# Edge phase: building the node one-hots (edgeN, edgeB) on ScalarE from a squared distance instead of edgeN on VectorE with an equality test

A Trainium2 kernel in raw Bass, reviewed for correctness before it was run.

## The reference

~~~python
import numpy as np
import jax
import jax.numpy as jnp
def _softmax(x, axis=-1):
    return jax.nn.softmax(x, axis=axis)
def _gelu(x):
    return jax.nn.gelu(x, approximate=True)
def _silu(x):
    return jax.nn.silu(x)
def _sigmoid(x):
    return jax.nn.sigmoid(x)
def _layernorm(x, axis=-1, eps=1e-05):
    m = jnp.mean(x, axis=axis, keepdims=True)
    v = jnp.var(x, axis=axis, keepdims=True)
    return (x - m) / jnp.sqrt(v + eps)
def _scatter_add(tgt, idx, src, axis=0):
    return tgt.at[idx].add(src)
def _segment_sum(src, seg, n):
    return jax.ops.segment_sum(src, seg, n)
kernel_name = 'mk_gnn_resnorm_d2_gnn_r8_77a32c'
def setup_inputs(seed: int=0):
    np.random.seed(seed)
    _w = jnp.asarray
    def _rec_inputs():
        import jax
        import jax.numpy as jnp
        _gk = jax.random.key(seed)
        x = -0.000202 + 1 * jax.random.normal(jax.random.fold_in(_gk, 1), (6250, 128), jnp.float32)
        src = jax.random.randint(jax.random.fold_in(_gk, 2), (200000,), 0, 6250, jnp.int32)
        dst = jax.random.randint(jax.random.fold_in(_gk, 3), (200000,), 0, 6250, jnp.int32)
        _o = jnp.argsort(dst, stable=True)
        src = src[_o]
        dst = dst[_o]
        edge_attr_128 = -4.21973e-05 + 0.999841 * jax.random.normal(jax.random.fold_in(_gk, 11), (200000, 128), jnp.float32)
        return (x, src, dst, edge_attr_128)
    x, src, dst, edge_attr_128 = _rec_inputs()
    def _L0_gnn_setup():
        import jax, jax.numpy as jnp
        import numpy as np
        HIDDEN = 128
        N_NODES = 6250
        N_EDGES = 75000
        EPS = 1e-05
        def _linear_params(key, fan_in, fan_out):
            kw, kb = jax.random.split(key)
            bound = 1.0 / np.sqrt(fan_in)
            W = jax.random.uniform(kw, (fan_in, fan_out), jnp.float32, -bound, bound)
            b = jax.random.uniform(kb, (fan_out,), jnp.float32, -bound, bound)
            return (W, b)
        def _mlp2(x, W1, b1, W2, b2):
            h = jax.nn.silu(x @ W1 + b1)
            return h @ W2 + b2
        def _layernorm(x, gamma, beta):
            mu = jnp.mean(x, axis=-1, keepdims=True)
            var = jnp.mean(jnp.square(x - mu), axis=-1, keepdims=True)
            return (x - mu) * jax.lax.rsqrt(var + EPS) * gamma + beta
        key = jax.random.key(seed)
        ks = jax.random.split(key, 8)
        h_node = jax.random.normal(ks[0], (N_NODES, HIDDEN), jnp.float32)
        h_edge = jax.random.normal(ks[1], (N_EDGES, HIDDEN), jnp.float32)
        edge_index = jax.random.randint(ks[2], (2, N_EDGES), 0, N_NODES, jnp.int64 if jax.config.jax_enable_x64 else jnp.int32)
        msg_W1, msg_b1 = _linear_params(ks[3], 3 * HIDDEN, HIDDEN)
        msg_W2, msg_b2 = _linear_params(ks[4], HIDDEN, HIDDEN)
        upd_W1, upd_b1 = _linear_params(ks[5], 2 * HIDDEN, HIDDEN)
        upd_W2, upd_b2 = _linear_params(ks[6], HIDDEN, HIDDEN)
        ln_gamma = jnp.ones((HIDDEN,), jnp.float32)
        ln_beta = jnp.zeros((HIDDEN,), jnp.float32)
        return {'h_node': h_node, 'h_edge': h_edge, 'edge_index': edge_index, 'msg_W1': msg_W1, 'msg_b1': msg_b1, 'msg_W2': msg_W2, 'msg_b2': msg_b2, 'upd_W1': upd_W1, 'upd_b1': upd_b1, 'upd_W2': upd_W2, 'upd_b2': upd_b2, 'ln_gamma': ln_gamma, 'ln_beta': ln_beta}
    _L0_gnn_all = _L0_gnn_setup()
    _L0_gnn_in = {k: v for k, v in _L0_gnn_all.items() if k in ('msg_W1', 'msg_b1', 'msg_W2', 'msg_b2', 'upd_W1', 'upd_b1', 'upd_W2', 'upd_b2', 'ln_gamma', 'ln_beta')}
    del _L0_gnn_all
    def _L1_gnn_setup():
        import jax, jax.numpy as jnp
        import numpy as np
        N_NODES = 6250
        N_EDGES = 100000
        D = 128
        key = jax.random.key(seed)
        k1, k2, k3, k4 = jax.random.split(key, 4)
        node_feat = jax.random.normal(k1, (N_NODES, D), dtype=jnp.float32)
        edge_index = jax.random.randint(k2, (2, N_EDGES), 0, N_NODES, dtype=jnp.int32)
        W1 = jax.random.normal(k3, (2 * D, D), dtype=jnp.float32) * (1.0 / np.sqrt(2 * D))
        b1 = jnp.zeros((D,), dtype=jnp.float32)
        W2 = jax.random.normal(k4, (D, D), dtype=jnp.float32) * (1.0 / np.sqrt(D))
        b2 = jnp.zeros((D,), dtype=jnp.float32)
        return {'node_feat': node_feat, 'edge_index': edge_index, 'W1': W1, 'b1': b1, 'W2': W2, 'b2': b2}
    _L1_gnn_all = _L1_gnn_setup()
    _L1_gnn_in = {k: v for k, v in _L1_gnn_all.items() if k in ('W1', 'b1', 'W2', 'b2')}
    del _L1_gnn_all
    return {'x': x, 'src': src, 'dst': dst, 'edge_attr_128': edge_attr_128, 'L0_gnn_msg_W1': _L0_gnn_in['msg_W1'], 'L0_gnn_msg_b1': _L0_gnn_in['msg_b1'], 'L0_gnn_msg_W2': _L0_gnn_in['msg_W2'], 'L0_gnn_msg_b2': _L0_gnn_in['msg_b2'], 'L0_gnn_upd_W1': _L0_gnn_in['upd_W1'], 'L0_gnn_upd_b1': _L0_gnn_in['upd_b1'], 'L0_gnn_upd_W2': _L0_gnn_in['upd_W2'], 'L0_gnn_upd_b2': _L0_gnn_in['upd_b2'], 'L0_gnn_ln_gamma': _L0_gnn_in['ln_gamma'], 'L0_gnn_ln_beta': _L0_gnn_in['ln_beta'], 'L1_gnn_W1': _L1_gnn_in['W1'], 'L1_gnn_b1': _L1_gnn_in['b1'], 'L1_gnn_W2': _L1_gnn_in['W2'], 'L1_gnn_b2': _L1_gnn_in['b2']}
def reference(x, src, dst, edge_attr_128, L0_gnn_msg_W1, L0_gnn_msg_b1, L0_gnn_msg_W2, L0_gnn_msg_b2, L0_gnn_upd_W1, L0_gnn_upd_b1, L0_gnn_upd_W2, L0_gnn_upd_b2, L0_gnn_ln_gamma, L0_gnn_ln_beta, L1_gnn_W1, L1_gnn_b1, L1_gnn_W2, L1_gnn_b2):
    import jax
    import jax.numpy as jnp
    def _L0_gnn_ref(h_node, h_edge, edge_index, msg_W1, msg_b1, msg_W2, msg_b2, upd_W1, upd_b1, upd_W2, upd_b2, ln_gamma, ln_beta):
        import jax, jax.numpy as jnp
        import numpy as np
        HIDDEN = 128
        N_NODES = 6250
        N_EDGES = 75000
        EPS = 1e-05
        def _linear_params(key, fan_in, fan_out):
            kw, kb = jax.random.split(key)
            bound = 1.0 / np.sqrt(fan_in)
            W = jax.random.uniform(kw, (fan_in, fan_out), jnp.float32, -bound, bound)
            b = jax.random.uniform(kb, (fan_out,), jnp.float32, -bound, bound)
            return (W, b)
        def _mlp2(x, W1, b1, W2, b2):
            h = jax.nn.silu(x @ W1 + b1)
            return h @ W2 + b2
        def _layernorm(x, gamma, beta):
            mu = jnp.mean(x, axis=-1, keepdims=True)
            var = jnp.mean(jnp.square(x - mu), axis=-1, keepdims=True)
            return (x - mu) * jax.lax.rsqrt(var + EPS) * gamma + beta
        src, dst = (edge_index[0], edge_index[1])
        m_in = jnp.concatenate([h_node[src], h_node[dst], h_edge], axis=-1)
        m = _mlp2(m_in, msg_W1, msg_b1, msg_W2, msg_b2)
        agg = jax.ops.segment_sum(m, dst, num_segments=h_node.shape[0])
        h_new = _mlp2(jnp.concatenate([h_node, agg], axis=-1), upd_W1, upd_b1, upd_W2, upd_b2)
        return _layernorm(h_node + h_new, ln_gamma, ln_beta)
    def _L1_gnn_ref(node_feat, edge_index, W1, b1, W2, b2):
        import jax, jax.numpy as jnp
        import numpy as np
        N_NODES = 6250
        N_EDGES = 100000
        D = 128
        src, dst = (edge_index[0], edge_index[1])
        n = node_feat.shape[0]
        msgs = node_feat[src]
        agg = jax.ops.segment_sum(msgs, dst, num_segments=n)
        deg = jax.ops.segment_sum(jnp.ones_like(dst, dtype=node_feat.dtype), dst, num_segments=n)
        agg = agg / jnp.maximum(deg, 1.0)[:, None]
        h = jnp.concatenate([node_feat, agg], axis=-1)
        h = jax.nn.relu(h @ W1 + b1)
        h = jax.nn.relu(h @ W2 + b2)
        return h
    edge_index = jnp.stack([src, dst])
    x = _layernorm(x + _L0_gnn_ref(x, edge_attr_128, edge_index, L0_gnn_msg_W1, L0_gnn_msg_b1, L0_gnn_msg_W2, L0_gnn_msg_b2, L0_gnn_upd_W1, L0_gnn_upd_b1, L0_gnn_upd_W2, L0_gnn_upd_b2, L0_gnn_ln_gamma, L0_gnn_ln_beta), axis=-1)
    x = _layernorm(x + _L1_gnn_ref(x, edge_index, L1_gnn_W1, L1_gnn_b1, L1_gnn_W2, L1_gnn_b2), axis=-1)
    return x
_drawn_inputs = setup_inputs
def setup_inputs(seed=0):
    import zlib
    import numpy as np
    out = dict(_drawn_inputs(seed))
    spreads = {'L0_gnn_ln_gamma': (1.0, 0.2),
     'L0_gnn_ln_beta': (0.0, 0.1),
     'L1_gnn_b1': (0.0, 0.1),
     'L1_gnn_b2': (0.0, 0.1)}
    factors = {'L0_gnn_upd_b1': 8.0}
    for name, (base, spread) in spreads.items():
        noise = np.random.default_rng([zlib.crc32(name.encode()), seed]).standard_normal(out[name].shape)
        drawn = base * np.exp(spread * noise) if base else spread * noise
        out[name] = jnp.asarray(drawn.astype(out[name].dtype))
    for name, factor in factors.items():
        out[name] = (out[name] * factor).astype(out[name].dtype)
    return out
~~~

## The kernel before

This version passed the check below.

Parts that the change does not touch are left out, as marked.

~~~python
import numpy as np
import concourse.bass as bass
from concourse import mybir
from contextlib import ExitStack
F32, BF16, F16, I32 = mybir.dt.float32, mybir.dt.bfloat16, mybir.dt.float16, mybir.dt.int32
ALU = mybir.AluOpType
ACT = mybir.ActivationFunctionType
AX = mybir.AxisListType
N_NODES, N_EDGES, D = 6250, 200000, 128
P = 128
QT, GQ = 4, 7
GT = QT * GQ
GE = GT * P
GROUPS = -(-N_EDGES // GE)
TILES = GROUPS * GT
QUADS = GROUPS * GQ
EP = TILES * P
NB = -(-N_NODES // P)
NP_ = NB * P
NW = NP_ + P
SPREAD = -(-(EP - N_EDGES) // (NP_ - N_NODES))
W0 = 20
WIN = [(0, 10), (2, 10), (5, 12), (8, 12)]
AB = 25
A2 = 2 * AB
ROFF = [A2 * sum(w for _, w in WIN[:j]) for j in range(QT)]
RCOLS = ROFF[-1] + A2 * WIN[-1][1]
GW = 120
QW = 32
WN = 40
LR, LC = 3, 44
KR = 5
NLO = [max(0, 16 * q - 10) for q in range(GQ)]
KQ = 3 * QW
CQ, RE = 2, 3
CE = CQ * QT * P
UB, LAST_B = 4, 46
SLACK = 40
U_LEN = 9
VB, RA, RT, LEAD = 14, 4, 6, 4
NQ = -(-(-(-N_EDGES // P)) // QT)
FULL = -(-N_EDGES // P)
LASTQ = P - W0
CLEARED = 96
CH = 7
CHUNKS = NB // CH
CN = CH * P
HN = CN // 2
SW = D + 1
SWP = 132
EPS = 1e-5
SKIP = 8192
# ... lines 53 to 76 left out
UNITS = plan_units()
VISITS = plan_visits(UNITS)
LAST_UNITS = [(lo, min(lo + UB, NB)) for lo in range(0, NB, UB)]
# ... lines 80 to 85 left out
LAST_AT = plan_last()
L_LEN = 8
ENDQ = LAST_AT[-1] + L_LEN + 1
UNIT_AT = {s0 + k: (u, k) for u, (lo, hi, s0) in enumerate(UNITS) for k in range(-4, U_LEN + 1)}
VISIT_AT = {s: i for i, (s, d, lo, hi) in enumerate(VISITS)}
LAST_VISIT = [max(i for i, (s, d, b0, b1) in enumerate(VISITS) if 112 * d - SLACK < P * hi) for lo, hi in LAST_UNITS]
# ... lines 92 to 102 left out
SLOT, BEFORE, ROUND = plan_slots()
# ... lines 104 to 116 left out
CHANGE = changes_of_sums()
def bass_gnn_two_layers(nc, x_nm, xT, eT, src_pt, dst_pt, src_row, dst_row, dst_first, dst_last,
                        mW1, mb1, mW2, mb2, uW1, ub1, uW2, ub2, gamma, beta, W1, b1, W2, b2, out,
                        force_general=False):
    def dram(name, shape, dt):
        return nc.dram_tensor(name, shape, dt).ap()
# ... lines 123 to 131 left out
    with ExitStack() as top:
        def sem(name, ctx=top):
            return ctx.enter_context(nc.semaphore(name))
        def sb(name, shape, dt=F32, ctx=top):
            return ctx.enter_context(nc.sbuf_tensor(name, shape, dt))
# ... lines 137 to 174 left out
def run_parts(nc, builders, prefixes, sem, v):
    parts = []
    for build, prefix in zip(builders, prefixes):
        with ExitStack() as ctx:
            parts.append(build(nc, ctx, sem, lambda n, s, d=F32: ctx.enter_context(nc.sbuf_tensor(prefix + n, s, d)), v))
# ... lines 180 to 202 left out
def build_prepare(nc, ctx, sem, sb, v):
# ... lines 204 to 212 left out
    RP, RQ = 98, 4
    RC = RQ * QT * P
# ... lines 215 to 224 left out
    PR, QR = 4, 4
# ... lines 226 to 230 left out
    ps_p, ps_q = ([ctx.enter_context(nc.psum_tensor(f"ps_{n}{i}", [P, 8, D], F32)) for i in range(2)] for n in "pq")
# ... lines 232 to 276 left out
    def gpsimd(pool):
# ... lines 278 to 294 left out
        for t, (w0, w) in zip(iotaK, WIN):
            n = A2 * w // KR
            pool.iota(t[:, :, 0:n], [[n, KR], [1, n]], base=w0, **wide).then_inc(made, 1)
        pool.wait_ge(made, 11)
        for m in (ident, identb):
            pool.affine_select(out=m[:], in_=m[:], compare_op=ALU.not_equal, fill=1.0, base=0,
                               pattern=[[-1, P]], channel_multiplier=1).then_inc(made, 1)
        pool.wait_ge(s_in, 16)
        for i in range(PR):
            pool.wait_ge(st_p[i], 16 * len(range(i, CHUNKS, PR)))
# ... lines 305 to 335 left out
    def scalar(act):
# ... lines 337 to 341 left out
        act.dma_start(F1_i[:], firsts[0:TILES].rearrange("(a t) -> a t", a=1)).then_inc(t_in, 16)
        act.dma_start(v["src_i"][0][:], v["src_pt"][:, 0:GT]).then_inc(s_in, 16)
        def copy_p(c):
            act.wait_ge(p_mm, c + 1)
            if c >= PR:
                act.wait_ge(st_p[c % PR], 16 * (c // PR))
            nc.scalar.activation(Pst[c % PR][:], ps_p[c % 2][:, 0:CH, :], ACT.Copy).then_inc(p_out, 1)
        def first_part(c):
            act.wait_ge(qf_out, c + 1)
            if c >= QR:
                act.wait_ge(st_q[c % QR], 16 * (c // QR))
            nc.scalar.activation(Qst[c % QR][:, :, 0, :], qf[c % 2][:], ACT.Copy).then_inc(q1_out, 1)
        def second_part(c):
            act.wait_ge(r_out, c + 1)
            nc.scalar.activation(Qst[c % QR][:, :, 1, :], qr[c % 2][:], ACT.Copy).then_inc(q2_out, 1)
        copy_p(0)
        first_part(0)
# ... lines 359 to 368 left out
        act.wait_ge(wt, 1)
        nc.scalar.activation(mw2T[:], ps_p[1][:, 0, :], ACT.Copy).then_inc(wt, 1)
        act.wait_ge(wt, 3)
        nc.scalar.activation(v["wagg"][:], ps_p[1][:, 1, :], ACT.Copy)
        nc.scalar.activation(v["bagg"][:], ps_p[1][0:1, 2, :], ACT.Copy).then_inc(weights_ready, 1)
    def vector(dve):
        n = [0]
# ... lines 376 to 379 left out
        V = nc.vector
        def checks():
# ... lines 382 to 390 left out
            F = F_i[:, 0:GT]
# ... lines 392 to 433 left out
        for i in range(CHUNKS + 2):
            if i == 2:
                checks()
            if i < CHUNKS:
# ... lines 438 to 440 left out
                V.tensor_tensor(qf[i % 2][:], ps_q[i % 2][:, 0:CH, :],
                                b1bc[:].unsqueeze(1).broadcast_to([P, CH, D]), ALU.add).then_inc(qf_out, 1)
            if 1 <= i <= CHUNKS:
                c = i - 1
# ... lines 445 to 454 left out
    def settled(eng):
        eng.wait_ge(made, 13)
        eng.wait_ge(s_in, 16)
        eng.wait_ge(flag_ready, 1)
        eng.wait_ge(weights_ready, 1)
# ... lines 460 to 465 left out
def build_edges(nc, ctx, sem, sb, v):
# ... lines 467 to 473 left out
    ps_pre = [ctx.enter_context(nc.psum_tensor(f"ps_pre{k}", [P, QT * D], F32)) for k in range(2)]
    ps_cnt = ctx.enter_context(nc.psum_tensor("ps_cnt", [P, 2, 512], F32))
    ps_sum = ctx.enter_context(nc.psum_tensor("ps_sum", [P, 512], F32))
    ps_l1 = [ctx.enter_context(nc.psum_tensor(f"ps_l1{k}", [P, 512], F32)) for k in range(2)]
    ps_u = ctx.enter_context(nc.psum_tensor("ps_u", [P, 512], F32))
    l1_mm = sem("l1_mm")
    u_xT_in, u_hidden, u_silu, u_out, u_scaled, u_skip, u_sum, u_sd, u_rs, u_x1, u_hi, u_lo, u_tr, u_xT = (
        sem(f"un_{n}") for n in ("xT_in", "hidden", "silu", "out", "scaled", "skip", "sum", "sd", "rs", "x1", "hi", "lo",
                                 "tr", "xT"))
    u_dv, x1_out, x1T_out = sem("un_parts"), sem("x1_out"), sem("x1T_out")
    either = iter((l1_mm, u_xT_in, u_hidden, u_silu, u_out, u_scaled, u_skip, u_sum, u_sd, u_rs, u_x1, u_hi, u_lo, u_tr, u_xT,
                   u_dv, x1_out, x1T_out))
    with ExitStack() as shared:
        gen = general_path(nc, shared, lambda n: next(either), lambda n, s, d=F32: shared.enter_context(nc.sbuf_tensor(n, s, d)),
# ... lines 488 to 492 left out
    x_u = sb("x_u", [P, UB, D])
    xT1_u = sb("xT1_u", [P, UB * P])
    st_u = sb("st_u", [P, UB, 6])
    mv_u = [sb(f"mv_u{k}", [P, UB, 2]) for k in range(2)]
    sd_u = [sb(f"sd_u{k}", [P, UB]) for k in range(2)]
    rs_u = [sb(f"rs_u{k}", [P, UB]) for k in range(2)]
    shift_u = sb("shift_u", [P, UB])
    dg = sb("dg", [P, UB])
    st_l, mv_l = sb("st_l", [P, UB, 6]), [sb(f"mv_l{k}", [P, UB, 2]) for k in range(2)]
    sd_l, rs_l, shift_l = ([sb(f"{n}_l{k}", [P, UB]) for k in range(2)] for n in ("sd", "rs", "shift"))
    A_v = [sb(f"A_v{r}", [P, VB * P], BF16) for r in range(RA)]
    dst_i = [v["dst_i0"], sb("dst_i1", [P, GT], I32)]
    first_i = [v["first_i0"], sb("first_i1", [P, GT], I32)]
    nodeE = [sb(f"nodeE{k}", [KQ, QT * P], BF16) for k in range(2)]
    Qw = [sb(f"Qw{k}", [KQ, GQ, D], BF16) for k in range(2)]
    rel_g = [sb(f"rel_g{k}", [P, GT]) for k in range(2)]
    rel_q = sb("rel_q", [P, GT])
    blk_i, low_i = sb("blk_i", [P, GT], I32), sb("low_i", [P, GT], I32)
    key = [sb(f"key{k}", [P, GT]) for k in range(2)]
    low = [sb(f"low{k}", [P, GT]) for k in range(2)]
    edgeN = [sb(f"edgeN{k}", [P, QT, WN]) for k in range(2)]
    edgeB = [sb(f"edgeB{k}", [P, QT, WN], BF16) for k in range(2)]
    edgeL = [sb(f"edgeL{k}", [P, QT, LR * LC], BF16) for k in range(2)]
    edgeK = [sb(f"edgeK{k}", [P, RCOLS], BF16) for k in range(2)]
    pre = [sb(f"pre{k}", [P, QT * D]) for k in range(2)]
    h = [sb(f"h{k}", [P, QT, D]) for k in range(2)]
    counts = [sb(f"counts{k}", [P, A2, P], BF16) for k in range(2)]
    carry = [sb(f"carry{k}", [P, A2], BF16) for k in range(2)]
    A_v += [edgeK[k][:, 0:VB * P] for k in range(2)]
    xT_l, x_l = [gath[:, i, :] for i in range(3)], [gath[:, 3 + i, :] for i in range(3)]
    hT_l, z_l = pre, [t[:, 0:UB * D] for t in eT_c]
    ps_h, ps_y = ps_pre, [ps_cnt[:, k, :] for k in range(2)]
    w1, w2, b1_sb, b2bc = v["w1"], v["w2"], v["b1_sb"], v["b2bc"]
    zrow, onesb = v["zrow"], v["onesb"]
    e_in, i_in, r_in = v["e_in"], v["i_in"], v["r_in"]
    s_in = [sem(f"s_in{k}") for k in range(2)]
    q_in = [sem(f"q_in{k}") for k in range(2)]
    c_out = [sem(f"c_out{k}") for k in range(2)]
    prepared = sem("prepared")
    nodes = sem("nodes")
    onehots = sem("onehots")
    pre_mm, cnt_mm, sum_mm = sem("pre_mm"), sem("cnt_mm"), sem("sum_mm")
    pre_add, silu, cnt_copy = sem("pre_add"), sem("silu"), sem("cnt_copy")
    carried = sem("carried")
    changed = sem("sums_changed")
    dv = sem("key_parts")
    a_in = [sem(f"av_in{r}") for r in range(RT)]
    l_xT_in, l_x_in, l_out = ([sem(f"l_{n}{i}") for i in range(3)] for n in ("xT_in", "x_in", "out"))
    l_mean, l_hidden, l_relu, l_y, l_z, l_var, l_sd, l_rs, l_norm, l_dv = (
        sem(f"l_{n}") for n in ("mean", "hidden", "relu", "y", "z", "var", "sd", "rs", "norm", "parts"))
    dg_io, dg_ready = sem("dg_io"), sem("dg_ready")
    def unit_at(s, k):
        u, j = UNIT_AT.get(s, (None, None))
        return u if j == k else None
    def columns(u):
        lo, hi, s0 = UNITS[u]
        return slice(lo * P, hi * P), hi - lo
    def last_at(s, k):
        return LAST_AT.index(s - k) if s - k in LAST_AT else None
    def last_columns(w):
        lo, hi = LAST_UNITS[w]
        return slice(lo * P, hi * P), hi - lo
    def sync(sp):
        v["settled"](sp)
        Q3 = v["Q_d"].rearrange("r (t n) -> (r t) n", t=3)
        def load_q(g):
            for q in range(GQ):
                base = sp.value_load(qbase[0:1, g * GQ + q:g * GQ + q + 1], min_val=0, max_val=3 * NP_ - 3)
                sp.dma_start(Qw[g % 2][:, q, :], Q3[bass.ds(base, KQ), :]).then_inc(q_in[g % 2], 16)
        def load_ids(g):
            k = g % 2
            sp.dma_start(src_i[k][:], v["src_pt"][:, g * GT:(g + 1) * GT]).then_inc(s_in[k], 16)
            sp.dma_start(dst_i[k][:], v["dst_pt"][:, g * GT:(g + 1) * GT]).then_inc(i_in[k], 16)
            sp.dma_start(first_i[k][:], v["dst_first"][g * GT:(g + 1) * GT].partition_broadcast(P)).then_inc(i_in[k], 16)
            load_q(g)
        def load_chunk_of(s):
            c = s // CQ + RE
            if s % CQ == CQ - 1 and c < QUADS // CQ and s < NQ:
                sp.wait_ge(nodes, s + 1)
                sp.dma_start(rel_c[c % RE][:], v["rel_d"][c * CE:(c + 1) * CE].partition_broadcast(KQ)).then_inc(r_in[c % RE], 16)
                sp.wait_ge(pre_mm, s + 1)
                sp.dma_start(eT_c[c % RE][:], v["eT"][:, c * CE:(c + 1) * CE]).then_inc(e_in[c % RE], 16)
        def store(g):
            sp.wait_ge(cnt_copy, min(g * GQ + GQ, NQ))
            sp.dma_start(v["A_d"][g], counts[g % 2][:, 0:NB, :].rearrange("p a d -> p (a d)")).then_inc(c_out[g % 2], 16)
        def load_visit(i):
            s, d, lo, hi = VISITS[i]
# ... lines 580 to 582 left out
            if r >= RA:
                sp.wait_ge(cnt_mm, NQ)
            sp.wait_ge(c_out[d % 2], 16 * (d // 2 + 1))
            sp.dma_start(A_v[r][:, 0:(hi - lo) * P], v["A_d"][d][:, lo * P:hi * P]).then_inc(a_in[r], 16)
        def unit_loads(s):
# ... lines 588 to 625 left out
        def load_last(w):
            cols, n = last_columns(w)
            r = w % 3
            if w == 0:
                sp.wait_ge(pre_add, NQ)
                sp.wait_ge(x1_out, 16 * len(UNITS))
                sp.wait_ge(x1T_out, 16 * len(UNITS))
# ... lines 633 to 645 left out
        def fast():
            load_q(0)
            load_ids(1)
            for s in range(ENDQ):
                g, q = divmod(s, GQ)
                load_chunk_of(s)
                if q == 1 and 1 <= g < GROUPS - 1:
                    sp.wait_ge(sum_mm, g * GQ)
                    load_ids(g + 1)
                if q == 1 and 1 <= g <= GROUPS:
# ... lines 656 to 669 left out
            for k in range(2):
                sp.wait_ge(c_out[k], 16 * (GROUPS // 2))
            sp.wait_ge(dg_io, 64 * len(UNITS))
            for r in range(3):
                sp.wait_ge(l_out[r], 16 * len(range(r, len(LAST_UNITS), 3)))
        fork(sp, flag, fast, gen["sync"], force_general)
    def gpsimd(pool):
        v["settled"](pool)
        def fast():
            for g in range(1, GROUPS):
                pool.wait_ge(s_in[g % 2], 16 * ((g + 1) // 2))
                for q in range(GQ):
                    pool.wait_ge(pre_add, (g - 1) * GQ + q + 1)
                    for t in range(QT):
                        c = q * QT + t
# ... lines 685 to 689 left out
            for w in range(len(LAST_UNITS)):
                cols, n = last_columns(w)
                pool.wait_ge(changed, CHANGE["visit", LAST_VISIT[w]])
                pool.wait_ge(dg_io, 64 * (1 + next(u for u, (b0, b1, s0) in enumerate(UNITS) if LAST_UNITS[w][1] <= b1)))
                nc.gpsimd.tensor_tensor(sumT[:, cols], sumT[:, cols], deg[:, cols], ALU.mult).then_inc(l_mean, 1)
        fork(pool, flag, fast, gen["gpsimd"], force_general)
    def vector(dve):
        v["settled"](dve)
        V = nc.vector
        def make_keys(g):
            k = g % 2
            if g > 0:
                dve.wait_ge(s_in[k], 16 * ((g + 1) // 2))
            dve.wait_ge(i_in[k], 32 * (g // 2 + 1))
            D3 = dst_i[k][:]
            Fg = first_i[k][:, 0:1].broadcast_to([P, GT])
            Fq = first_i[k][:].rearrange("p (q t) -> p q t", t=QT)[:, :, 0:1].broadcast_to([P, GQ, QT])
            V.tensor_tensor(rel_g[k][:], D3, Fg, ALU.subtract)
            V.tensor_tensor(rel_q[:].rearrange("p (q t) -> p q t", t=QT), D3.rearrange("p (q t) -> p q t", t=QT),
                            Fq, ALU.subtract)
            V.tensor_scalar(blk_i[:], src_i[k][:], 7, None, ALU.arith_shift_right)
            V.tensor_scalar(low_i[:], src_i[k][:], P - 1, None, ALU.bitwise_and).then_inc(dv, 1)
            dve.wait_ge(dv, g + 1)
            V.tensor_copy(low[k][:], low_i[:])
            kq, bq, rq = (t[:].rearrange("p (q t) -> p q t", t=QT) for t in (key[k], blk_i, rel_q))
            for j, (w0, w) in enumerate(WIN):
                V.scalar_tensor_tensor(kq[:, :, j], bq[:, :, j], float(w), rq[:, :, j], ALU.mult, ALU.add)
        def clear(g):
            if g >= 2:
                dve.wait_ge(c_out[g % 2], 16 * (g // 2))
            V.memset(counts[g % 2][:, :, CLEARED if (g + 1) * GQ <= NQ else 0:P], 0.0).then_inc(prepared, 1)
        def expand(s):
            c, o = s // CQ, (s % CQ) * QT * P
            if s % CQ == 0:
                dve.wait_ge(r_in[c % RE], 16 * (c // RE + 1))
            if s >= 2:
                dve.wait_ge(pre_mm, s - 1)
            V.tensor_scalar(nodeE[s % 2][:], rel_c[c % RE][:, o:o + QT * P], pid[0:KQ, 0:1], None, ALU.is_equal).then_inc(nodes, 1)
        def hots(s):
            x, k, q = s % 2, (s // GQ) % 2, s % GQ
            if s >= 2:
                dve.wait_ge(sum_mm, s - 1)
                dve.wait_ge(cnt_mm, s - 1)
            for j in range(QT):
                V.tensor_scalar(edgeN[x][:, j, :], iotaN[:, q, :, 0:WN // KR], rel_g[k][:, q * QT + j:q * QT + j + 1], None,
                                ALU.is_equal)
            for j in range(QT):
                V.tensor_scalar(edgeL[x][:, j, :], iotaL[:, :, 0:LC], low[k][:, q * QT + j:q * QT + j + 1], None, ALU.is_equal)
            for j, (w0, w) in enumerate(WIN):
                last = V.tensor_scalar(edgeK[x][:, ROFF[j]:ROFF[j] + A2 * w], iotaK[j][:, :, 0:A2 * w // KR],
                                       key[k][:, q * QT + j:q * QT + j + 1], None, ALU.is_equal)
            last.then_inc(onehots, 1)
        def add(s):
            g, q = divmod(s, GQ)
            dve.wait_ge(pre_mm, s + 1)
            dve.wait_ge(g_in[q], 16 * (QT * g + min(QT, FULL - s * QT)))
            if s >= 2:
                dve.wait_ge(silu, s - 1)
            V.tensor_tensor(pre[s % 2][:], ps_pre[s % 2][:], gath[:, q, :], ALU.add).then_inc(pre_add, 1)
        def add_sums(g):
            base = dve.value_load(gbase[0:1, g:g + 1], min_val=0, max_val=NP_ - 1)
            dve.wait_ge(sum_mm, min((g + 1) * GQ, NQ))
            if g >= 1:
                dve.wait_ge(changed, CHANGE["sums", g] - 1)
            V.tensor_tensor(sumT[:, bass.ds(base, P)], ps_sum[:, 0:P], sumT[:, bass.ds(base, P)], ALU.add)
            V.tensor_tensor(deg[0:1, bass.ds(base, P)], ps_sum[0:1, P:2 * P], deg[0:1, bass.ds(base, P)],
                            ALU.add).then_inc(changed, 1)
        def add_visit(i):
            base = dve.value_load(gbase[0:1, VISITS[i][1]:VISITS[i][1] + 1], min_val=0, max_val=NP_ - 1)
            dve.wait_ge(l1_mm, i + 1)
            dve.wait_ge(changed, CHANGE["visit", i] - 1)
            V.tensor_tensor(sumT[:, bass.ds(base, GW)], ps_l1[i % 2][:, 0:GW], sumT[:, bass.ds(base, GW)],
                            ALU.add).then_inc(changed, 1)
        parts = [0]
        def link(ins):
# ... lines 765 to 767 left out
        def unit_step(s):
# ... lines 769 to 808 left out
            if u is not None:
# ... lines 810 to 812 left out
                V.scalar_tensor_tensor(shift_u[:, 0:n], mv_u[1][:, 0:n, 0], -1.0, rs_u[1][:, 0:n], ALU.mult,
                                       ALU.mult).then_inc(u_rs, 1)
            u = unit_at(s, 8)
            if u is not None:
# ... lines 817 to 830 left out
        def last_step(s):
            w = last_at(s, 3)
            if w is not None:
# ... lines 834 to 838 left out
                V.tensor_tensor(z, ps_y[k][:, 0:n * D].rearrange("p (j n) -> p j n", n=D),
                                b2bc[:].unsqueeze(1).broadcast_to([P, n, D]), ALU.add).then_inc(l_z, 1)
                dve.wait_ge(l_z, 2 * w + 1)
                dve.wait_ge(l_x_in[w % 3], 16 * (w // 3 + 1))
                V.scalar_tensor_tensor(z, z, 0.0, x_l[w % 3].rearrange("p (j n) -> p j n", n=D)[:, 0:n, :], ALU.max,
                                       ALU.add).then_inc(l_z, 1)
                dve.wait_ge(l_z, 2 * w + 2)
                for j in range(n):
# ... lines 847 to 854 left out
            if w is not None:
# ... lines 856 to 858 left out
                V.scalar_tensor_tensor(shift_l[k][:, 0:n], mv_l[k][:, 0:n, 0], -1.0, rs_l[k][:, 0:n], ALU.mult,
                                       ALU.mult).then_inc(l_rs, 1)
        def fast():
            make_keys(0)
            clear(0)
            expand(0)
            expand(1)
            dve.wait_ge(prepared, 1)
            hots(0)
            for s in range(ENDQ):
# ... lines 869 to 875 left out
                if s + 1 < NQ:
                    if q == GQ - 1:
                        dve.wait_ge(prepared, g + 2)
                    hots(s + 1)
                if s - 1 in VISIT_AT:
# ... lines 881 to 888 left out
    def tensor(pe):
        v["settled"](pe)
        T = nc.tensor
        def products(s):
# ... lines 893 to 896 left out
            if q == 0:
                pe.wait_ge(q_in[g % 2], GQ * 16 * (g // 2 + 1))
            pe.wait_ge(nodes, s + 1)
            if s >= 2:
                pe.wait_ge(pre_add, s - 1)
            for t in range(QT):
                e0 = ((s % CQ) * QT + t) * P
                o = ps_pre[x][:, t * D:(t + 1) * D]
                T.matmul(o, eT_c[c % RE][:, e0:e0 + P], wc[:], start=True, stop=False)
                last = T.matmul(o, nodeE[x][:, t * P:(t + 1) * P], Qw[g % 2][:, q, :], start=False, stop=True)
            last.then_inc(pre_mm, 1)
        def count(s):
            g, q = divmod(s, GQ)
            x = s % 2
            pe.wait_ge(onehots, s + 1)
            if s >= 1:
                pe.wait_ge(cnt_copy, s)
            for b in range(2):
                o = ps_cnt[:, b, 0:AB * W0].rearrange("p (a d) -> p a d", d=W0)
# ... lines 916 to 919 left out
            if q > 0:
                pe.wait_ge(carried, g * (GQ - 1) + q)
                for b in range(2):
                    o = ps_cnt[:, b, 0:AB * W0].rearrange("p (a d) -> p a d", d=W0)
                    last = T.matmul(o[:, :, 0:1], identb[:], carry[x][:, b * AB:(b + 1) * AB].unsqueeze(2),
                                    start=False, stop=True, skip_group_check=True)
            last.then_inc(cnt_mm, 1)
        def sums(s):
            g, q = divmod(s, GQ)
            x = s % 2
            pe.wait_ge(silu, s + 1)
            if q == 0:
                if g > 0:
# ... lines 933 to 937 left out
            for t in range(QT):
                last = T.matmul(ps_sum[:, P + NLO[q]:P + NLO[q] + WN], onesb[:], edgeB[x][:, t, :], start=False, stop=True,
                                skip_group_check=True)
            last.then_inc(sum_mm, 1)
        def visit(i):
            s, d, lo, hi = VISITS[i]
            A = A_v[SLOT[i]]
# ... lines 945 to 992 left out
        def last_step(s):
            w = last_at(s, 0)
            if w is not None:
# ... lines 996 to 998 left out
                if w == 0:
                    pe.wait_ge(v["l1_in"], 64)
                    pe.wait_ge(pre_add, NQ)
                    pe.wait_ge(cnt_copy, NQ)
                if w >= 2:
                    pe.wait_ge(l_relu, w - 1)
# ... lines 1005 to 1017 left out
        def fast():
            products(0)
            count(0)
            for s in range(ENDQ):
                if s + 1 < NQ:
                    products(s + 1)
                unit_step(s)
                if s in VISIT_AT:
                    visit(VISIT_AT[s])
                last_step(s)
                if s < NQ:
                    sums(s)
                if s + 1 < NQ:
                    count(s + 1)
        fork(pe, flag, fast, gen["tensor"], force_general)
    def scalar(act):
        v["settled"](act)
        A = nc.scalar
        def copy_counts(s, off, off_next):
            g, q = divmod(s, GQ)
            k, x = g % 2, s % 2
            if q == 0:
                act.wait_ge(prepared, g + 1)
            act.wait_ge(cnt_mm, s + 1)
            A.activation(counts[k][:].rearrange("p (b a) d -> p b a d", b=2)[:, :, :, bass.ds(off, W0)],
                         ps_cnt[:, :, 0:AB * W0].rearrange("p b (a d) -> p b a d", d=W0),
                         ACT.Copy).then_inc(cnt_copy, 1)
            if q < GQ - 1 and s + 1 < NQ:
                act.wait_ge(cnt_copy, s + 1)
                A.activation(carry[1 - x][:].unsqueeze(2), counts[k][:, :, bass.ds(off_next, 1)],
                             ACT.Copy).then_inc(carried, 1)
        def activate(s):
            x = s % 2
            act.wait_ge(pre_add, s + 1)
            if s >= 2:
                act.wait_ge(sum_mm, s - 1)
            act.wait_ge(onehots, s + 1)
            A.activation(edgeB[x][:], edgeN[x][:], ACT.Copy)
            A.activation(h[x][:, :, 0:D], pre[x][:].rearrange("p (t n) -> p t n", n=D), ACT.Silu).then_inc(silu, 1)
        def unit_step(s):
            u = unit_at(s, 0)
            if u is not None:
                cols, n = columns(u)
                act.wait_ge(u_hidden, u + 1)
                if u > 0:
                    act.wait_ge(u_out, u)
                A.activation(hT_u[:, 0:n * P], ps_u[:, 0:n * P], ACT.Silu, bias=ub1[:, 0:1]).then_inc(u_silu, 1)
            for k, at in ((0, 3), (1, 5)):
                u = unit_at(s, at)
                if u is not None:
                    n = columns(u)[1]
                    act.wait_ge((u_scaled, u_sum)[k], u + 1)
                    A.activation(sd_u[k][:, 0:n], mv_u[k][:, 0:n, 1], ACT.Sqrt, bias=eps_col[:, 0:1]).then_inc(u_sd, 1)
            u = unit_at(s, 7)
            if u is not None:
                lo, hi, s0 = UNITS[u]
                act.wait_ge(u_rs, u + 1)
                if u > 0:
                    act.wait_ge(u_lo, u)
                    act.wait_ge(u_tr, u)
                    act.wait_ge(x1_out, 16 * u)
                for j in range(hi - lo):
                    last = A.activation(x_u[:, j, :], z_u[:, j, :], ACT.Identity, scale=rs_u[1][:, j:j + 1], bias=shift_u[:, j:j + 1])
                last.then_inc(u_x1, 1)
                act.wait_ge(u_x1, u + 1)
                A.activation(x1h[:, lo:hi, 0, :], x_u[:, 0:hi - lo, :], ACT.Copy).then_inc(u_hi, 1)
            u = unit_at(s, 8)
            if u is not None:
                cols, n = columns(u)
                act.wait_ge(u_tr, u + 1)
                if u > 0:
                    act.wait_ge(x1T_out, 16 * u)
                A.activation(xT1_u[:, 0:n * P], ps_u[:, 0:n * P], ACT.Copy).then_inc(u_xT, 1)
        def last_step(s):
            w = last_at(s, 1)
            if w is not None:
                n, k = last_columns(w)[1], w % 2
                act.wait_ge(l_hidden, w + 1)
                if w == 0:
                    act.wait_ge(silu, NQ)
                if w >= 2:
                    act.wait_ge(l_y, w - 1)
                A.activation(hT_l[k][:, 0:n * P], ps_h[k][:, 0:n * P], ACT.Relu, bias=b1_sb[:, 0:1]).then_inc(l_relu, 1)
            w = last_at(s, 4)
            if w is not None:
                n, k = last_columns(w)[1], w % 2
                act.wait_ge(l_var, w + 1)
                if w >= 2:
                    act.wait_ge(l_rs, w - 1)
                A.activation(sd_l[k][:, 0:n], mv_l[k][:, 0:n, 1], ACT.Sqrt, bias=eps_col[:, 0:1]).then_inc(l_sd, 1)
            w = last_at(s, 6)
            if w is not None:
                n, k = last_columns(w)[1], w % 2
                z = z_l[w % 3].rearrange("p (j n) -> p j n", n=D)
                act.wait_ge(l_rs, w + 1)
                for j in range(n):
                    last = A.activation(z[:, j, :], z[:, j, :], ACT.Identity, scale=rs_l[k][:, j:j + 1], bias=shift_l[k][:, j:j + 1])
                last.then_inc(l_norm, 1)
        def fast():
            off = 0
            for s in range(ENDQ):
                if s < NQ:
                    activate(s)
                    off_next = 0
                    if s % GQ < GQ - 1 and s + 1 < NQ:
                        off_next = act.value_load(offs[0:1, s + 1:s + 2], min_val=0, max_val=LASTQ)
                    copy_counts(s, off, off_next)
                    off = off_next
                unit_step(s)
                last_step(s)
        fork(act, flag, fast, gen["scalar"], force_general)
    fast_only = [*s_in, *q_in, *c_out, prepared, nodes, onehots, pre_mm, cnt_mm, sum_mm, pre_add, silu, cnt_copy, carried,
                 changed, dv, *a_in, *l_xT_in, *l_x_in, *l_out, l_mean, l_hidden, l_relu, l_y, l_z, l_var, l_sd, l_rs, l_norm,
                 l_dv, dg_io, dg_ready]
    return dict(sync=sync, tensor=tensor, scalar=scalar, gpsimd=gpsimd, vector=vector, fast_only=fast_only)
def fork(eng, flag, fast, general, force_general):
    bad = eng.value_load(flag[0:1, 0:1], min_val=0, max_val=1)
    if force_general is None:
        fast()
        return
    with eng.If(bad == (2 if force_general else 0)):
        fast()
    with eng.Else():
        general(eng)
def general_path(nc, ctx, sem, sb, v, layer, e_buf, ps_a, ps_b):
    ident, wc, acc_d = v["ident"], v["wc"], v["acc_d"]
    L = f"{layer}"
    src_c, dst_c = sb("g_src" + L, [P, 1], I32), sb("g_dst" + L, [P, 1], I32)
    dst_r = sb("g_dst_r" + L, [P, P], I32)
    same = sb("g_same" + L, [P, P])
    before = sb("g_before" + L, [P, P])
    tmp = sb("g_tmp" + L, [P, P])
    dup = sb("g_dup" + L, [P, 1])
# ... lines 1151 to 1163 left out
    DVE_STEPS = 7
# ... lines 1165 to 1210 left out
    def vector(dve):
        V = nc.vector
        dve.wait_ge(mk, 2)
        with dve.Fori(0, TILES) as t:
# ... lines 1215 to 1229 left out
            if layer == 0:
                dve.wait_ge(ga["rows"], 16 * (t + 1))
                dve.wait_ge(ga["q"], 16 * (t + 1))
                dve.wait_ge(pm, 2 * t + 1)
                V.tensor_tensor(tmp[:], ps_a[:, 0:D], rows[:], ALU.add).then_inc(sm, 1)
                for part in range(3):
                    dve.wait_ge(sm, 4 * t + part + 1)
                    V.tensor_tensor(tmp[:], tmp[:], q_rows[:, part * D:(part + 1) * D], ALU.add).then_inc(sm, 1)
                dve.wait_ge(pm, 2 * t + 2)
            else:
                dve.wait_ge(pm, t + 1)
            V.tensor_tensor(new[:, 0:SW], ps_b[:, 0:SW], old[:, 0:SW], ALU.add).then_inc(vm, 1)
    def scalar(act):
        act.sem_inc(bc, 1)
# ... lines 1244 to 1253 left out
    def tensor(pe):
        T = nc.tensor
# ... lines 1256 to 1270 left out
def build_nodes(nc, ctx, sem, sb, v):
# ... lines 1272 to 1275 left out
    for build, prefix in ((update_0, "u0_"), (sums_1, ""), (update_1, "")):
        with ExitStack() as part:
            parts.append(build(nc, part, sem, lambda n, s, d=F32: part.enter_context(nc.sbuf_tensor(prefix + n, s, d)), v))
# ... lines 1279 to 1322 left out
def update_0(nc, ctx, sem, sb, v):
# ... lines 1324 to 1326 left out
    R, RB = 3, 4
# ... lines 1328 to 1339 left out
    ps_h, ps_y, ps_t = ([ctx.enter_context(nc.psum_tensor(f"u0_{n}{i}", [P, 2, 512], F32)) for i in range(m)]
# ... lines 1341 to 1366 left out
    def transpose(pe, c):
        T = nc.tensor
# ... lines 1369 to 1375 left out
    def tensor(pe):
        T = nc.tensor
# ... lines 1378 to 1406 left out
    def scalar(act):
        A = nc.scalar
        for i in range(CHUNKS + 4):
            if i < CHUNKS:
                act.wait_ge(h_mm, i + 1)
                if i >= 2:
                    act.wait_ge(y_mm, i - 1)
                A.activation(hT_c[i % 2][:], ps_h[i % 2][:, :, 0:HN], ACT.Silu, bias=ub1[:, 0:1]).then_inc(h_act, 1)
            if 1 <= i <= CHUNKS:
                act.wait_ge(var_ok[0], i)
# ... lines 1417 to 1426 left out
            if i >= 4:
                c = i - 4
                act.wait_ge(t_mm, c + 1)
                A.activation(x1T[:, c * CN:c * CN + 4 * P], ps_t[:, 0, :], ACT.Copy)
                A.activation(x1T[:, c * CN + 4 * P:(c + 1) * CN], ps_t[:, 1, 0:3 * P], ACT.Copy).then_inc(t_cp, 1)
    def gpsimd(pool):
        G = nc.gpsimd
        def bc(t):
            return t[:].unsqueeze(1).broadcast_to([P, CH, D])
        for i in range(CHUNKS + 4):
            if i < CHUNKS:
# ... lines 1438 to 1440 left out
                G.tensor_tensor(xbeta[i % RB][:], x_c[i % R][:], bc(bbc), ALU.add)
                G.tensor_tensor(x_c[i % R][:], x_c[i % R][:], bc(ub2bc), ALU.add).then_inc(x_ready, 1)
            if 1 <= i <= CHUNKS:
                c = i - 1
                pool.wait_ge(norm1, c + 1)
                G.tensor_tensor(z[:, blocks(c), :], z[:, blocks(c), :], bc(gbc), ALU.mult).then_inc(scaled, 1)
    def vector(dve):
        V = nc.vector
# ... lines 1449 to 1453 left out
        for i in range(CHUNKS + 3):
# ... lines 1455 to 1457 left out
            if i < CHUNKS:
# ... lines 1459 to 1462 left out
                V.tensor_tensor(z[:, i * CH + 4:(i + 1) * CH, :], ps_y[:, 1, 0:3 * D].rearrange("p (j n) -> p j n", n=D),
                                x_c[i % R][:, 4:CH, :], ALU.add).then_inc(z_add, 1)
                dve.wait_ge(z_add, i + 1)
                row_stats(V, link, z, st, mv[0], i).then_inc(var_ok[0], 1)
            if 2 <= i < CHUNKS + 2:
                c = i - 2
                dve.wait_ge(scaled, c + 1)
                V.tensor_tensor(z[:, blocks(c), :], z[:, blocks(c), :], xbeta[c % RB][:], ALU.add).then_inc(added, 1)
                dve.wait_ge(added, c + 1)
                if i < CHUNKS:
# ... lines 1473 to 1487 left out
def sums_1(nc, ctx, sem, sb, v):
    ps = [ctx.enter_context(nc.psum_tensor(f"ps_n{i}", [P, 512], F32)) for i in range(2)]
# ... lines 1490 to 1515 left out
def update_1(nc, ctx, sem, sb, v):
# ... lines 1517 to 1524 left out
    ps_h, ps_y = ([ctx.enter_context(nc.psum_tensor(f"u1_{n}{i}", [P, 2, 512], F32)) for i in range(2)] for n in "hy")
# ... lines 1526 to 1533 left out
    def gpsimd(pool):
        pool.wait_ge(v["rdeg_in"], 16)
        for c in range(CHUNKS):
            cols = slice(c * CN, (c + 1) * CN)
            nc.gpsimd.tensor_tensor(sumT[:, cols], sumT[:, cols], rdeg[:, cols], ALU.mult).then_inc(scaled, 1)
    def tensor(pe):
        T = nc.tensor
# ... lines 1541 to 1569 left out
    def scalar(act):
        for i in range(CHUNKS + 2):
            if i < CHUNKS:
                act.wait_ge(h_mm, i + 1)
                if i >= 2:
                    act.wait_ge(y_mm, i - 1)
                nc.scalar.activation(hT_c[i % 2][:], ps_h[i % 2][:, :, 0:HN], ACT.Relu, bias=b1[:, 0:1]).then_inc(h_act, 1)
            if i >= 2:
                c = i - 2
# ... lines 1579 to 1585 left out
    def vector(dve):
        V = nc.vector
# ... lines 1588 to 1610 left out
def kernel(x, src, dst, edge_attr_128, L0_gnn_msg_W1, L0_gnn_msg_b1, L0_gnn_msg_W2, L0_gnn_msg_b2, L0_gnn_upd_W1,
# ... lines 1612 to 1637 left out
    aps = {k: nc.dram_tensor(k, a.shape, mybir.dt.from_np(a.dtype), kind="ExternalInput").ap() for k, a in arrays.items()}
    out = nc.dram_tensor("out", (NP_, D), F32, kind="ExternalOutput").ap()
# ... lines 1640 to 1643 left out
~~~

## The change

The change takes work off VectorE in the fast path. The four `is_equal` instructions per quad that built `edgeN` become ScalarE activations, and the ScalarE copy that derived `edgeB` is replaced by another activation. ScalarE squares `rel - iota` into `farN`, then writes `Relu(1 - farN)` to both `edgeN` and `edgeB`, which is 1 at distance zero and 0 at any other integer distance. The one-hots for quad s+1 are made during step s, and two new semaphores, `keyed` and `far`, announce the group's keys and the finished distances.

~~~diff
--- before.py
+++ after.py
@@ -510,8 +510,9 @@
     blk_i, low_i = sb("blk_i", [P, GT], I32), sb("low_i", [P, GT], I32)
     key = [sb(f"key{k}", [P, GT]) for k in range(2)]
     low = [sb(f"low{k}", [P, GT]) for k in range(2)]
     edgeN = [sb(f"edgeN{k}", [P, QT, WN]) for k in range(2)]
+    farN = sb("farN", [P, QT, WN])
     edgeB = [sb(f"edgeB{k}", [P, QT, WN], BF16) for k in range(2)]
     edgeL = [sb(f"edgeL{k}", [P, QT, LR * LC], BF16) for k in range(2)]
     edgeK = [sb(f"edgeK{k}", [P, RCOLS], BF16) for k in range(2)]
     pre = [sb(f"pre{k}", [P, QT * D]) for k in range(2)]
@@ -530,8 +531,9 @@
     c_out = [sem(f"c_out{k}") for k in range(2)]
     prepared = sem("prepared")
     nodes = sem("nodes")
     onehots = sem("onehots")
+    keyed, far = sem("keyed"), sem("far")
     pre_mm, cnt_mm, sum_mm = sem("pre_mm"), sem("cnt_mm"), sem("sum_mm")
     pre_add, silu, cnt_copy = sem("pre_add"), sem("silu"), sem("cnt_copy")
     carried = sem("carried")
     changed = sem("sums_changed")
@@ -712,9 +714,10 @@
             dve.wait_ge(dv, g + 1)
             V.tensor_copy(low[k][:], low_i[:])
             kq, bq, rq = (t[:].rearrange("p (q t) -> p q t", t=QT) for t in (key[k], blk_i, rel_q))
             for j, (w0, w) in enumerate(WIN):
-                V.scalar_tensor_tensor(kq[:, :, j], bq[:, :, j], float(w), rq[:, :, j], ALU.mult, ALU.add)
+                last = V.scalar_tensor_tensor(kq[:, :, j], bq[:, :, j], float(w), rq[:, :, j], ALU.mult, ALU.add)
+            last.then_inc(keyed, 1)
         def clear(g):
             if g >= 2:
                 dve.wait_ge(c_out[g % 2], 16 * (g // 2))
             V.memset(counts[g % 2][:, :, CLEARED if (g + 1) * GQ <= NQ else 0:P], 0.0).then_inc(prepared, 1)
@@ -727,13 +730,9 @@
             V.tensor_scalar(nodeE[s % 2][:], rel_c[c % RE][:, o:o + QT * P], pid[0:KQ, 0:1], None, ALU.is_equal).then_inc(nodes, 1)
         def hots(s):
             x, k, q = s % 2, (s // GQ) % 2, s % GQ
             if s >= 2:
-                dve.wait_ge(sum_mm, s - 1)
                 dve.wait_ge(cnt_mm, s - 1)
-            for j in range(QT):
-                V.tensor_scalar(edgeN[x][:, j, :], iotaN[:, q, :, 0:WN // KR], rel_g[k][:, q * QT + j:q * QT + j + 1], None,
-                                ALU.is_equal)
             for j in range(QT):
                 V.tensor_scalar(edgeL[x][:, j, :], iotaL[:, :, 0:LC], low[k][:, q * QT + j:q * QT + j + 1], None, ALU.is_equal)
             for j, (w0, w) in enumerate(WIN):
                 last = V.tensor_scalar(edgeK[x][:, ROFF[j]:ROFF[j] + A2 * w], iotaK[j][:, :, 0:A2 * w // KR],
@@ -1045,16 +1044,32 @@
             if q < GQ - 1 and s + 1 < NQ:
                 act.wait_ge(cnt_copy, s + 1)
                 A.activation(carry[1 - x][:].unsqueeze(2), counts[k][:, :, bass.ds(off_next, 1)],
                              ACT.Copy).then_inc(carried, 1)
+        def distances(s):
+            k, q = (s // GQ) % 2, s % GQ
+            act.wait_ge(keyed, s // GQ + 1)
+            for j in range(QT):
+                last = A.activation(farN[:, j, :], iotaN[:, q, :, 0:WN // KR], ACT.Square, scale=-1.0,
+                                    bias=rel_g[k][:, q * QT + j:q * QT + j + 1])
+            last.then_inc(far, 1)
+        def equals(s):
+            x = s % 2
+            act.wait_ge(far, s + 1)
+            if s >= 2:
+                act.wait_ge(sum_mm, s - 1)
+            A.activation(edgeN[x][:], farN[:], ACT.Relu, scale=-1.0, bias=1.0)
+            A.activation(edgeB[x][:], farN[:], ACT.Relu, scale=-1.0, bias=1.0)
         def activate(s):
             x = s % 2
+            if s + 1 < NQ:
+                distances(s + 1)
             act.wait_ge(pre_add, s + 1)
             if s >= 2:
                 act.wait_ge(sum_mm, s - 1)
-            act.wait_ge(onehots, s + 1)
-            A.activation(edgeB[x][:], edgeN[x][:], ACT.Copy)
             A.activation(h[x][:, :, 0:D], pre[x][:].rearrange("p (t n) -> p t n", n=D), ACT.Silu).then_inc(silu, 1)
+            if s + 1 < NQ:
+                equals(s + 1)
         def unit_step(s):
             u = unit_at(s, 0)
             if u is not None:
                 cols, n = columns(u)
@@ -1114,8 +1129,10 @@
                     last = A.activation(z[:, j, :], z[:, j, :], ACT.Identity, scale=rs_l[k][:, j:j + 1], bias=shift_l[k][:, j:j + 1])
                 last.then_inc(l_norm, 1)
         def fast():
             off = 0
+            distances(0)
+            equals(0)
             for s in range(ENDQ):
                 if s < NQ:
                     activate(s)
                     off_next = 0
@@ -1125,9 +1142,9 @@
                     off = off_next
                 unit_step(s)
                 last_step(s)
         fork(act, flag, fast, gen["scalar"], force_general)
-    fast_only = [*s_in, *q_in, *c_out, prepared, nodes, onehots, pre_mm, cnt_mm, sum_mm, pre_add, silu, cnt_copy, carried,
+    fast_only = [*s_in, *q_in, *c_out, prepared, nodes, onehots, keyed, far, pre_mm, cnt_mm, sum_mm, pre_add, silu, cnt_copy, carried,
                  changed, dv, *a_in, *l_xT_in, *l_x_in, *l_out, l_mean, l_hidden, l_relu, l_y, l_z, l_var, l_sd, l_rs, l_norm,
                  l_dv, dg_io, dg_ready]
     return dict(sync=sync, tensor=tensor, scalar=scalar, gpsimd=gpsimd, vector=vector, fast_only=fast_only)
 def fork(eng, flag, fast, general, force_general):
~~~

## The check

The check is the build for the chip, then a run in the instruction-level simulator with its race detector on. The run must end, and the outputs must be finite and agree with the reference within bounds. The ways it can end:

A. it passes
B. a data race: two accesses to the same memory (SBUF, PSUM or DRAM) that nothing orders, a PSUM bank conflict among them
C. a semaphore race: a wait that different increments can meet, or an increment or clear that is not ordered with a wait and can change what the wait sees
D. deadlock or hang: instructions wait on each other for ever, whether the build finds the cycle, the simulator stops, or the run times out
E. NaN or inf turns up in an output or on the way
F. wrong values: finite, but they differ from the reference by more than the check allows
G. a read of memory that was never written or still holds another tile's data, or an access out of bounds
H. the build refuses the kernel: no space, an operand or instruction that the hardware rules do not allow, or a check of the builder such as low-precision accumulation
I. the chip stops the program with an error

## The review, before the run

**`rel_g`, now read across engines.** `make_keys` on VectorE writes it and `distances` on ScalarE reads it.
- Read after write: `last.then_inc(keyed, 1)` sits on the last instruction of `make_keys`, after the `rel_g` write. ScalarE waits `keyed >= s // GQ + 1`. `make_keys` runs once for each of 56 groups, and the last quad, s = 390, needs 56.
- Write after read: `make_keys(g+1)` overwrites the buffer of group g-1, last read by `distances(7g-1)`. `make_keys` first waits on `i_in[k]`. For g >= 1 the DMA behind that wait is issued only after `sp.wait_ge(sum_mm, g * GQ)`. `sum_mm = 7g` means `sums(7g-1)` ran, so `silu >= 7g`, and that Silu follows `distances(7g-1)` in ScalarE order. Group 1 has no earlier reader. Safe.

**`edgeN` and `edgeB`.** `equals` writes them and `sums` on TensorE reads them.
- `sums(s)` waits `silu >= s+1`. `equals(s)` precedes Silu(s) in the ScalarE stream, the same reliance the old `edgeB` copy had.
- Reuse: `equals(s)` waits `sum_mm >= s-1`, which is the end of `sums(s-2)`, the previous user of buffer `s % 2`.
- VectorE no longer touches `edgeN`, so dropping `sum_mm` from `hots` is right. `edgeL` and `edgeK` keep the `cnt_mm` wait. `pre` has its own `silu` wait and `add_sums` its own `sum_mm` wait.
- ScalarE loses its `onehots` wait, but nothing it reads still comes from `hots`. `copy_counts` is covered by `cnt_mm`.

**`farN`, a single buffer.** This is the place that deserves the least trust.
- Read after write is closed: `act.wait_ge(far, s + 1)`, with one increment per `distances`.
- Write after read has only ScalarE's program order. `equals(0)` is followed at once by `distances(1)`, and at group ends `copy_counts` has no wait on ScalarE's own work either. ScalarE is a strict FIFO, so a later write should not overtake an earlier read. `update_0` does the same on GpSimd: one instruction reads `x_c`, and the next overwrites it without a wait. A detector that demanded a semaphore here would report a race.

**Deadlock.**
- In step s, `equals(s+1)` needs `sums(s-1)`. `copy_counts(s)`, next on ScalarE, already needed `count(s)`, which TensorE issues after `sums(s-1)`. Silu(s) is issued before that wait. No new cycle.
- `distances(s+1)` at q = 6 needs `make_keys(g+1)`. VectorE must run that before `hots(s+1)`, and of ScalarE's increments the `add` calls up to step s wait directly only for `silu >= s-1`, from earlier ScalarE steps. The ids come from SP at q = 1. No cycle seen, though 14 lines of the VectorE loop are hidden.

**Semaphores.** Each new one has a single producing engine: `keyed` ends at 56 and `far` at 391. Both join `fast_only`. Two more semaphores should fit.

**Build.**
- `farN[:, j, :]` is 40 wide while the input is `[P, 5, 8]`. Element counts agree. The old `tensor_scalar` used the same mismatch, and activation likely takes it too.
- `bias=1.0` is an immediate and needs no constant column.
- `farN` adds 640 bytes per partition. The many aliased buffers show SBUF is tight, and the total is not visible.

**Numerics.** ScalarE computes `func(scale * in + bias)`, so Square receives `rel - iota`, exact for these integers. Distance 0 gives 1 and distance 1 gives 0. Larger distances go negative and Relu clips them. bf16 holds 0 and 1 exactly. Out-of-window edges still give 0.

**Uninitialised reads.** `iotaN` is read through the same slice as before, and `settled` orders it for ScalarE. All of `farN` is written before `equals`.

Chances: A 0.70, B 0.13, C 0.01, D 0.04, E 0.01, F 0.02, G 0.01, H 0.07, I 0.01.

Forecast: A.

## The result

The version failed with a data race.

~~~text
RaceCondition: Single-core race (core 0)
WRITE(farN) without proper synchronization with prior op READ(farN) which is Activation instruction #35, but this WRITE is only synchronized with Activation instructions through #33.
Prior Instruction I-27664 : ACT Activation out=[dt.bfloat16@edgeB0_set:[[160, 128], [1, 160]]] in=[dt.float32@farN_set:[[160, 128], [1, 160]], 1, -1, 0] func=ActivationFunctionType.Relu 
Current Instruction I-27666 : ACT Activation wait:S[keyed]>=1 out=[dt.float32@farN_set:[[160, 128], [1, 40]]] in=[dt.float16@iotaN_set+50:[[350, 128], [10, 5], [1, 8]], dt.float32@rel_g0_set+4:[[28, 128], [1, 1]], -1, 0] func=ActivationFunctionType.Square 
~~~

## The repair

A later version passed the same check. Against the failing version:

~~~diff
--- before.py
+++ after.py
@@ -526,19 +526,19 @@
     w1, w2, b1_sb, b2bc = v["w1"], v["w2"], v["b1_sb"], v["b2bc"]
     zrow, onesb = v["zrow"], v["onesb"]
     e_in, i_in, r_in = v["e_in"], v["i_in"], v["r_in"]
     s_in = [sem(f"s_in{k}") for k in range(2)]
     q_in = [sem(f"q_in{k}") for k in range(2)]
     c_out = [sem(f"c_out{k}") for k in range(2)]
     prepared = sem("prepared")
     nodes = sem("nodes")
     onehots = sem("onehots")
-    keyed, far = sem("keyed"), sem("far")
+    keyed, far, near = sem("keyed"), sem("far"), sem("near")
     pre_mm, cnt_mm, sum_mm = sem("pre_mm"), sem("cnt_mm"), sem("sum_mm")
     pre_add, silu, cnt_copy = sem("pre_add"), sem("silu"), sem("cnt_copy")
     carried = sem("carried")
     changed = sem("sums_changed")
     dv = sem("key_parts")
     a_in = [sem(f"av_in{r}") for r in range(RT)]
     l_xT_in, l_x_in, l_out = ([sem(f"l_{n}{i}") for i in range(3)] for n in ("xT_in", "x_in", "out"))
     l_mean, l_hidden, l_relu, l_y, l_z, l_var, l_sd, l_rs, l_norm, l_dv = (
         sem(f"l_{n}") for n in ("mean", "hidden", "relu", "y", "z", "var", "sd", "rs", "norm", "parts"))
@@ -1042,29 +1042,31 @@
                          ps_cnt[:, :, 0:AB * W0].rearrange("p b (a d) -> p b a d", d=W0),
                          ACT.Copy).then_inc(cnt_copy, 1)
             if q < GQ - 1 and s + 1 < NQ:
                 act.wait_ge(cnt_copy, s + 1)
                 A.activation(carry[1 - x][:].unsqueeze(2), counts[k][:, :, bass.ds(off_next, 1)],
                              ACT.Copy).then_inc(carried, 1)
         def distances(s):
             k, q = (s // GQ) % 2, s % GQ
             act.wait_ge(keyed, s // GQ + 1)
+            if s >= 1:
+                act.wait_ge(near, s)
             for j in range(QT):
                 last = A.activation(farN[:, j, :], iotaN[:, q, :, 0:WN // KR], ACT.Square, scale=-1.0,
                                     bias=rel_g[k][:, q * QT + j:q * QT + j + 1])
             last.then_inc(far, 1)
         def equals(s):
             x = s % 2
             act.wait_ge(far, s + 1)
             if s >= 2:
                 act.wait_ge(sum_mm, s - 1)
             A.activation(edgeN[x][:], farN[:], ACT.Relu, scale=-1.0, bias=1.0)
-            A.activation(edgeB[x][:], farN[:], ACT.Relu, scale=-1.0, bias=1.0)
+            A.activation(edgeB[x][:], farN[:], ACT.Relu, scale=-1.0, bias=1.0).then_inc(near, 1)
         def activate(s):
             x = s % 2
             if s + 1 < NQ:
                 distances(s + 1)
             act.wait_ge(pre_add, s + 1)
             if s >= 2:
                 act.wait_ge(sum_mm, s - 1)
             A.activation(h[x][:, :, 0:D], pre[x][:].rearrange("p (t n) -> p t n", n=D), ACT.Silu).then_inc(silu, 1)
             if s + 1 < NQ:
@@ -1137,19 +1139,19 @@
                     activate(s)
                     off_next = 0
                     if s % GQ < GQ - 1 and s + 1 < NQ:
                         off_next = act.value_load(offs[0:1, s + 1:s + 2], min_val=0, max_val=LASTQ)
                     copy_counts(s, off, off_next)
                     off = off_next
                 unit_step(s)
                 last_step(s)
         fork(act, flag, fast, gen["scalar"], force_general)
-    fast_only = [*s_in, *q_in, *c_out, prepared, nodes, onehots, keyed, far, pre_mm, cnt_mm, sum_mm, pre_add, silu, cnt_copy, carried,
+    fast_only = [*s_in, *q_in, *c_out, prepared, nodes, onehots, keyed, far, near, pre_mm, cnt_mm, sum_mm, pre_add, silu, cnt_copy, carried,
                  changed, dv, *a_in, *l_xT_in, *l_x_in, *l_out, l_mean, l_hidden, l_relu, l_y, l_z, l_var, l_sd, l_rs, l_norm,
                  l_dv, dg_io, dg_ready]
     return dict(sync=sync, tensor=tensor, scalar=scalar, gpsimd=gpsimd, vector=vector, fast_only=fast_only)
 def fork(eng, flag, fast, general, force_general):
     bad = eng.value_load(flag[0:1, 0:1], min_val=0, max_val=1)
     if force_general is None:
         fast()
         return
     with eng.If(bad == (2 if force_general else 0)):
~~~

## Which parts matter

Each of these was run through the same check:

- only the part of the repair at lines 535 to 535 (from `keyed, far = sem("keyed"), sem("far")`) of the failing version: failed with a data race, as before
- the repair without its part at lines 1051 to 1051 (from `for j in range(QT):`) of the failing version: failed with a data race, as before
- the repair without its part at lines 1061 to 1061 (from `A.activation(edgeB[x][:], farN[:], ACT.Relu, scale=-1.0, bias=1.0)`) of the failing version: deadlocked ("DeadlockException: Deadlock detected! / simulate(): machine quiescent with 39 timeline(s) still parked — deadlock: /   core 0 I-27667: parked on SemWait { wait: SyncWait { sync_type: semaphore, id: 185, ant_name: Some("near"), wait_mode: sem_ge_imm, wait_value: Some(1), wait_reg: None }, receive_overhead_ns: 8 }")
- the repair without its part at lines 1146 to 1146 (from `fast_only = [*s_in, *q_in, *c_out, prepared, nodes, onehots, keyed, fa`) of the failing version: passed the check

## Why

**The fault.** The change adds a single buffer, `farN`, that ScalarE both writes and reads. `distances(s)` writes it with four Squares. `equals(s)` reads it with two Relus, one into `edgeN` and one into `edgeB`. The next `distances` overwrites it. The write-then-read direction has a semaphore, `act.wait_ge(far, s + 1)`. The read-then-overwrite direction has only ScalarE's program order, which the race detector does not accept as order.

**The first failing pair.** `fast()` issues `distances(0)` and `equals(0)`, then enters the loop, where `activate(0)` calls `distances(1)` first. The message fits this exactly:
- The prior read is the Relu into `edgeB0`, the last instruction of `equals(0)`.
- The current write reads `iotaN_set+50`. A partition of `iotaN` holds 350 elements, 50 for each of the seven values of `q`, so `q = 1`.
- It takes `rel_g0_set+4` as bias, so `q * QT + j = 4` and `j = 0`.
- It waits `S[keyed]>=1`, so the group is 0. This is the first Square of `distances(1)`.

The numbers #35 and #33 fit too. `equals(0)` waited for `far >= 1`, which sits on the fourth Square of `distances(0)`. That proves completion up to that Square, #33. The two Relus after it are #34 and #35, and nothing makes ScalarE wait for them. `keyed` comes from VectorE and says nothing about them.

**Later trips.** `distances(s + 1)` runs in step s, after `copy_counts(s - 1)`. On most trips that call ends with ScalarE waiting for its own `cnt_copy`, raised after `equals(s)`, so the reads are already proven complete. That wait is skipped when `q == GQ - 1`, so a trip after a group end can lack it as well. That later case was not run separately; the one message shown names the first pair.

**The repair.** Two lines do the work. `.then_inc(near, 1)` on the `edgeB` Relu marks the end of the reads. `act.wait_ge(near, s)` in `distances(s)` holds the overwrite until `equals(0)` to `equals(s-1)` have completed, which is s increments. One increment on the second Relu was enough in this check: the message counts synchronisation "through" an instruction number, and the earlier Relu comes before it on the same engine.

The part runs agree:
- With only the declaration, the race remains.
- Without the wait, the race remains.
- Without the increment, the kernel deadlocks. In ScalarE order `equals(0)` comes first and should raise `near`; `distances(1)` follows and waits for `near` to reach 1, which no instruction now raises. The tool shows that wait parked, with `wait_value: Some(1)`.
- Without the `fast_only` entry, the check passes, so that line has nothing to do with this fault.

The wait puts real completion order between the reads and the overwrite. It is a cure, not a way of hiding the pair from the detector. No cycle arises, since `equals(s-1)` always stands before `distances(s)` in ScalarE's own stream.

**Not settled.** The code that consumes `fast_only` is left out, so the runs do not show what its entry protects. A second `farN` buffer instead of the wait was not run.

## On a chip

Nothing shown settles this. The Trainium skill's page "ScalarE: Activation LUTs" says back-to-back activations overlap by about 93 ns, but the same-engine data hazards between two instructions that the skill's VectorE page reports as measured are reads after writes, not an overwrite after a read. ScalarE has one SBUF read port and a strict FIFO queue, so a later write overtaking the earlier read looks unlikely, but that is inference and not a measured guarantee.

## The review in hindsight

The review found the right place. It named `farN` as the least trusted buffer, saw that "`equals(0)` is followed at once by `distances(1)`", and noted that group ends lack a wait as well. It even said that a detector demanding a semaphore there would report a race. It then chose A and gave B 0.13.

The step that went wrong is resting the forecast on "ScalarE is a strict FIFO, so a later write should not overtake an earlier read." Nothing shown makes that sentence false of the chip, but it does not answer the check. FIFO queueing concerns the order in which instructions are issued. The check asks whether the earlier read is proven complete, and that was assumed without checking.

The support offered was `update_0` on GpSimd, where one instruction reads `x_c` and the next overwrites it. That is another engine, and no line shown establishes that this code runs in the check: the lines that decide whether `build_nodes` runs are left out. It could not carry the conclusion.

The code gave the opposite hint. ScalarE waits on its own semaphores at `act.wait_ge(far, s + 1)`, `act.wait_ge(cnt_copy, s + 1)` and `act.wait_ge(u_x1, u + 1)`. Those guard reads after writes, but they show that at those places program order on ScalarE is not treated as enough. With a single buffer and no wait in the other direction, the suspicion was never closed by a line of code.

The checks of `rel_g`, `edgeN`, `edgeB`, the build and the deadlock question were consistent with the later pass.

## What to carry to other kernels

When a change adds a single scratch buffer that one engine writes, reads and writes again, look for a semaphore in both directions: write to read, and last read to next write. Program order on ScalarE did not count as order in this check, even between two neighbouring instructions. Look at the first trip and at the trips where a conditional wait is skipped, since a wait placed for another purpose may cover the rest. Add the wait and its increment together: here the wait without the increment deadlocked.
